# A change to a kernel

A Trainium2 kernel in raw Bass. Each change is traced through the code before it is run; then its result is given, and at the end why.

## The inputs

From the reference program:

~~~python
kernel_name = 'mk_perceiver_d1_seqx_r8_4521a3'
~~~

The reference program's inputs, by name, type and shape:

~~~text
x: float32 [1, 128, 512]
ctx_4096: float32 [1, 2048, 512]
L0_xattn_Wq: float32 [512, 4096]
L0_xattn_Wk: float32 [512, 1024]
L0_xattn_Wv: float32 [512, 1024]
L0_xattn_Wo: float32 [4096, 512]
L0_xattn_q_norm_w: float32 [128]
L0_xattn_k_norm_w: float32 [128]
L0_attn_in_proj_w: float32 [10304, 512]
L0_attn_conv_weight: float32 [6144, 4]
L0_attn_conv_bias: float32 [6144]
L0_attn_dt_bias: float32 [64]
L0_attn_A_log: float32 [64]
L0_attn_D: float32 [64]
L0_attn_norm_weight: float32 [4096]
L0_attn_out_proj_w: float32 [512, 4096]
L0_ffn_weight: float32 [512, 512]
L0_ffn_bias: float32 [512]
L0_ffn_lora_A: float32 [3, 16, 512]
L0_ffn_lora_B: float32 [3, 512, 16]
L0_ffn_lora_start_indices: int32 [4]
~~~

## The kernel

This version passes the check below. Parts that the changes do not touch are left out, as marked.

~~~python
from contextlib import ExitStack
import numpy as np
import concourse.bass as bass
from concourse import mybir
F32 = mybir.dt.float32
F32R = mybir.dt.float32r
I32 = mybir.dt.int32
ALU = mybir.AluOpType
ACT = mybir.ActivationFunctionType
AX = mybir.AxisListType
P = 128
Q = 128
CTX = 2048
KV = CTX + Q
DM = 512
DC = DM // P
HD = 128
HEADS, GROUPS = 32, 8
HPG = HEADS // GROUPS
TILES = KV // P
CHUNK = 512
CHUNKS = CTX // CHUNK
PARTS = CHUNKS + 1
SCORE_BANKS = 7
KT_BATCH = 4
KT_BATCHES = -(-TILES // KT_BATCH)
KN_SLOTS = 2 * KT_BATCH
RMS_EPS = 1e-6
MH, MP, MN, MG = 64, 64, 128, 8
MI = MH * MP
GW = MI // MG
GH = MH // MG
CONV = MI + 2 * MG * MN
TAPS = 4
XBC_TILES = CONV // P
X_TILES = MI // P
BLK = 512
BC_BLKS = 2 * MG * MN // BLK
TPB = BLK // P
LN_EPS = 1e-5
ADAPTERS, RANK = 3, 16
AR = ADAPTERS * RANK
def perceiver_program(nc, x, ctx_t, wq, wkv, wo, q_norm, k_norm, w_xbc, w_gate, w_dt, conv_w, conv_b,
                      dt_bias, a_log, d_skip, norm_w, w_out, ffn_w, ffn_b, lora_a, lora_b, starts, picks, out):
    st = ExitStack()
    with st:
        def sem(name):
            return st.enter_context(nc.semaphore(name))
        def sb(name, shape, dt=F32):
            return st.enter_context(nc.sbuf_tensor(name, shape, dt))
# ... lines 51 to 66 left out
        bank = [st.enter_context(nc.psum_tensor(f"bank{n}", [P, 512], F32)) for n in range(8)]
        at = ExitStack()
        def asb(name, shape, dt=F32):
            return at.enter_context(nc.sbuf_tensor(name, shape, dt))
# ... lines 71 to 119 left out
        after = sb("after", [P, P], F32R)
# ... lines 121 to 189 left out
        kn_ok = sem("kn_ok")
        v_hi_ok = sem("v_hi_ok")
        v_lo_ok = sem("v_lo_ok")
        k_tp = sem("k_tp")
        kt_hi_ok = sem("kt_hi_ok")
        kt_lo_ok = sem("kt_lo_ok")
        p_tp = sem("p_tp")
        pt_hi_ok = sem("pt_hi_ok")
# ... lines 198 to 204 left out
        pool_step = sem("pool_step")
        act_step = sem("act_step")
        w_in_in = [sem(f"w_in_in{n}") for n in range(8)]
        small2_in = sem("small2_in")
        norm_in = sem("norm_in")
        ffn_in = sem("ffn_in")
        xnt_ok = sem("xnt_ok")
        xnt_hi_ok = sem("xnt_hi_ok")
        xnt_lo_ok = sem("xnt_lo_ok")
        wg_hi_ok = sem("wg_hi_ok")
        wg_lo_ok = sem("wg_lo_ok")
        dt_done = sem("dt_done")
        blk_done = sem("blk_done")
        tap0_ok = sem("tap0_ok")
        taps_ok = sem("taps_ok")
        conv_ok = sem("conv_ok")
        x_tp = sem("x_tp")
        xs_ok = sem("xs_ok")
        gate_ok = sem("gate_ok")
        gatew_ok = sem("gatew_ok")
        sp_act = sem("sp_act")
        sp_dve = sem("sp_dve")
        dt_ok = sem("dt_ok")
        cb_done = sem("cb_done")
        gm_ok = sem("gm_ok")
        seg_ok = sem("seg_ok")
        seg_lo_ok = sem("seg_lo_ok")
        a_split = sem("a_split")
        seg_done = sem("seg_done")
        dec_ok = sem("dec_ok")
        mix_ok = sem("mix_ok")
        dtx_ok = sem("dtx_ok")
        xd_ok = sem("xd_ok")
        y_done = sem("y_done")
        y_ok = sem("y_ok")
        g_ms_ok = sem("g_ms_ok")
        g_rs_ok = sem("g_rs_ok")
        yn_ok = sem("yn_ok")
        y_tp = sem("y_tp")
        yt_ok = sem("yt_ok")
        op_done = sem("op_done")
        res_final = sem("res_final")
        la_done = sem("la_done")
        lt_ok = sem("lt_ok")
        ffn_done = sem("ffn_done")
        fin_ok = sem("fin_ok")
        out_done = sem("out_done")
        LOOPED = GROUPS - 2
        SMALL_LOADS, FFN_LOADS = 6, 6
        BIG = [("bc", n) for n in range(BC_BLKS)]
        for t in range(MG + 3):
            BIG += [("x", t), ("gate", t)] if t < MG else []
            BIG += [("out", t - 3)] if t >= 3 else []
        N_SC = HPG * CHUNKS
        N_EX = HPG * PARTS
        HALF = CHUNK // 2
        HALVES = CTX // HALF
        block = st.enter_context(nc.Block())
        q_bank, out_bank, key_bank = bank[2], bank[6], bank[7]
        def exp_bank(more, j):
            return bank[j % 2] if more else bank[2 + j % 4]
        def pt(more, j):
            if more or j % 4 < 2:
                return pt_hi[j % 2][:, :], pt_lo[j % 2][:, :]
            return wq_hi[:, j % 2, :], wq_lo[:, j % 2, :]
        FIRST_KV_BANKS = (1, 3, 4, 5, 6)
        def kv_bank(p, j):
            return bank[FIRST_KV_BANKS[j % 5]] if isinstance(p, int) and p == 0 else bank[3 + j % 3]
        def wo_bank(h):
            return bank[5 + h % 2]
        SCORE_ORDER = [1, 2, 0] + list(range(3, HPG * CHUNKS))
        EARLY = 5
        def exps_before(n):
            return n // CHUNKS * PARTS + n % CHUNKS + 1
        def big_buffer(kind, k):
            return w_in[BIG.index((kind, k)) % 8]
        def conv_tile(c, t):
            return X_TILES + TPB * c + t if c < BC_BLKS else TPB * (c - BC_BLKS) + t
        def conv_bank(c):
            return bank[(2, 3, 6, 0)[c]] if c < BC_BLKS else bank[2]
        def blocks_to(kind, k):
            at = BIG.index((kind, k))
            return sum(name != "out" for name, _ in BIG[:at + 1])
        def batch_tiles(b):
            return range(KT_BATCH * b, min(KT_BATCH * b + KT_BATCH, TILES))
        FILL = (14, 16, 10)
        @block.sync
        def _(sp):
            sp.dma_start(wkv_raw[:, :, :], wkv[0]).then_inc(wkv_in, 16)
            for n in range(HALVES):
                sp.dma_start(probs[:, :, n * HALF:(n + 1) * HALF], ctx_t[:, :, n * HALF:(n + 1) * HALF])\
                    .then_inc(ctx_in[n], 16)
                if n == 1:
                    sp.dma_start(res[:, :], x).then_inc(x_in, 16)
                if n == 3:
                    sp.dma_start(wx_raw[:, :, :], wq[0]).then_inc(wx_in, 16)
                    sp.dma_start(qkw[:, 0:1], q_norm).then_inc(small_in, 16)
                    sp.dma_start(qkw[:, 1:2], k_norm).then_inc(small_in, 16)
            for dst, src in ((wdt[:, :, :], w_dt), (cw[:, :, :], conv_w), (cb[:, :], conv_b),
                             (dtb[:, :], dt_bias.broadcast_to([P, MH])), (alog[:, :], a_log.broadcast_to([P, MH])),
                             (dskip[:, :], d_skip.broadcast_to([P, MH]))):
                sp.dma_start(dst, src).then_inc(small2_in, 16)
            sp.wait_ge(wq_ok, 1)
            sp.dma_start(wx_raw[:, :, :], wq[1]).then_inc(wx_in, 16)
            def load(dst, src, g, done):
                src = src[g] if isinstance(g, int) else src[bass.ds(g, 1)].rearrange("g p c n -> p (g c) n")
                sp.dma_start(dst[:, :, :], src).then_inc(done, 16)
            def group(i, more, more_q):
                if more:
                    sp.wait_ge(wkv_ok, i + 1)
                    load(wkv_raw, wkv, i + 1, wkv_in)
                    sp.wait_ge(wq_ok, i + 2)
                else:
                    sp.wait_ge(wo_ok, i)
                load(wx_raw, wo, i, wx_in)
                if more_q:
                    sp.wait_ge(wo_ok, i + 1)
                    load(wx_raw, wq, i + 2, wx_in)
            with sp.Fori(0, LOOPED) as i:
                group(i, True, True)
            group(LOOPED, True, False)
            group(LOOPED + 1, False, False)
            sp.wait_ge(kv_done, TILES * GROUPS)
            sources = {"bc": lambda k: w_xbc[MG + k], "x": lambda k: w_xbc[k], "gate": lambda k: w_gate[k],
                       "out": lambda k: w_out[k]}
            def load_big(m):
                kind, k = BIG[m]
                if m >= 8:
                    kind_before, k_before = BIG[m - 8]
                    if kind_before == "out":
                        sp.wait_ge(op_done, k_before + 1)
                    elif kind_before == "gate":
                        sp.wait_ge(wg_lo_ok, DC * (k_before + 1))
                    else:
                        sp.wait_ge(blk_done, blocks_to(kind_before, k_before))
                sp.dma_start(w_in[m % 8][:, :, :], sources[kind](k)).then_inc(w_in_in[m % 8], 16)
# ... lines 341 to 354 left out
        def _(pool):
            steps = [0]
            def link(ins):
                steps[0] += 1
                ins.then_inc(pool_step, 1)
                pool.wait_ge(pool_step, steps[0])
# ... lines 361 to 368 left out
            def layernorm_root(n):
                pool.wait_ge(ln_var, n)
                nc.gpsimd.tensor_tensor(rstd[:, :], mv[:, 1:2], neghalf[:, 0:1], ALU.pow).then_inc(ln_rs, 1)
            def flat(t):
                return t[:, :, :].rearrange("p c n -> p (c n)")
            def split_wkv(p):
                pool.wait_ge(wkv_in, p * 16 + 16)
                pool.wait_ge(kv_done, p * TILES)
                r, h, l = flat(wkv_raw), flat(wkv_hi), flat(wkv_lo)
                nc.gpsimd.tensor_tensor(h, r, zero1[:, 0:1].broadcast_to([P, DC * 2 * HD]), ALU.add).then_inc(wkv_hi_ok, 1)
                pool.wait_ge(wkv_hi_ok, p + 1)
                nc.gpsimd.tensor_tensor(l, r, h, ALU.subtract).then_inc(wkv_ok, 1)
            def lo_quarter(hi_ok, count, k, hi, lo, done):
                pool.wait_ge(hi_ok, count + (k + 1))
                part = nc.gpsimd.tensor_tensor(lo[:, k, :], wx_raw[:, k, :], hi[:, k, :], ALU.subtract)
                if k == 3:
                    part.then_inc(done, 1)
            def key_root(p, j):
                pool.wait_ge(k_ms_ok, p * TILES + (j + 1))
                nc.gpsimd.tensor_tensor(k_rs[:, j:j + 1], k_ms[:, j:j + 1], rms_eps[:, 0:1], ALU.add).then_inc(k_rs_ok, 1)
                pool.wait_ge(k_rs_ok, p * (2 * TILES) + (2 * j + 1))
                nc.gpsimd.tensor_tensor(k_rs[:, j:j + 1], k_rs[:, j:j + 1], neghalf[:, 0:1], ALU.pow).then_inc(k_rs_ok, 1)
            def query_root(p):
                pool.wait_ge(q_ms_ok, p + 1)
                nc.gpsimd.tensor_tensor(q_rs[:, :], q_ms[:, :], inv_hd[:, :], ALU.mult).then_inc(q_rs_ok, 1)
                pool.wait_ge(q_rs_ok, p * 3 + 1)
                nc.gpsimd.tensor_tensor(q_rs[:, :], q_rs[:, :], rms_eps[:, :], ALU.add).then_inc(q_rs_ok, 1)
                pool.wait_ge(q_rs_ok, p * 3 + 2)
                nc.gpsimd.tensor_tensor(q_rs[:, :], q_rs[:, :], neghalf[:, 0:HPG], ALU.pow).then_inc(q_rs_ok, 1)
# ... lines 398 to 406 left out
            def group(i, more, more_q):
                if more:
                    split_wkv(i + 1)
                for j in range(TILES):
                    if more:
                        key_root(i + 1, j)
                        if j == 2:
                            query_root(i + 1)
                    if 3 <= j < 7:
                        lo_quarter(wo_hi_ok, i * 4, j - 3, wo_hi, wo_lo, wo_ok)
                    if 13 <= j and more_q:
                        lo_quarter(wq_hi_ok, i * 4 + 8, j - 13, wq_hi, wq_lo, wq_ok)
            with pool.Fori(0, LOOPED) as i:
# ... lines 420 to 431 left out
            def segments_lo(g):
                if g >= 2:
                    pool.wait_ge(seg_done, 2 * (g - 1))
                nc.gpsimd.tensor_tensor(seg_lo[g % 2][:, :, :],
                                        a_lo[:, g * GH:(g + 1) * GH].unsqueeze(2).broadcast_to([P, GH, P]),
                                        upto[:, :].unsqueeze(1).broadcast_to([P, GH, P]), ALU.mult).then_inc(seg_lo_ok, 1)
            def group_inputs(g):
                x3 = xs[:, g * GW:(g + 1) * GW].rearrange("p (h d) -> p h d", h=GH)
                pool.wait_ge(xs_ok, g + 1)
                if g >= 2:
                    pool.wait_ge(y_done, g - 1)
                    pool.wait_ge(y_ok, g - 1)
                nc.gpsimd.tensor_tensor(dtx[g % 2][:, :].rearrange("p (h d) -> p h d", h=GH), x3,
                                        dt[:, g * GH:(g + 1) * GH].unsqueeze(2).broadcast_to([P, GH, MP]),
                                        ALU.mult).then_inc(dtx_ok, 1)
                nc.gpsimd.tensor_tensor(xd[g % 2][:, :].rearrange("p (h d) -> p h d", h=GH), x3,
                                        dskip[:, g * GH:(g + 1) * GH].unsqueeze(2).broadcast_to([P, GH, MP]),
                                        ALU.mult).then_inc(xd_ok, 1)
            def group_root(g):
                r = slice(g, g + 1)
                pool.wait_ge(g_ms_ok, g + 1)
                link(nc.gpsimd.tensor_scalar(g_rs[:, r], g_ms[:, r], 1.0 / GW, LN_EPS, ALU.mult, ALU.add))
                nc.gpsimd.tensor_tensor(g_rs[:, r], g_rs[:, r], neghalf[:, 0:1], ALU.pow).then_inc(g_rs_ok, 1)
            def gate_lo(g, chunks):
                w = big_buffer("gate", g)
                for k in chunks:
                    pool.wait_ge(wg_hi_ok, DC * g + k + 1)
                    nc.gpsimd.tensor_tensor(wg_lo[:, k, :], w[:, k, :], wg_hi[:, k, :], ALU.subtract).then_inc(wg_lo_ok, 1)
            gate_lo(0, range(DC))
            for t in range(MG + 2):
                if 1 <= t <= MG:
                    group_inputs(t - 1)
                if t < MG:
                    segments_lo(t)
                if t + 1 < MG:
                    gate_lo(t + 1, range(2))
                if t >= 2:
                    group_root(t - 2)
                if t + 1 < MG:
                    gate_lo(t + 1, range(2, DC))
            layernorm_root(3)
        @block.scalar
        def _(act):
            def hi_part(dst, src, done):
                nc.scalar.activation(dst, src, ACT.Copy).then_inc(done, 1)
            def key_squares(p, j):
                act.wait_ge(kv_done, p * TILES + (j + 1))
                if not (isinstance(p, int) and j == 0):
                    act.wait_ge(k_ms_ok, p * TILES + j)
                nc.scalar.activation(junk[:, :], kv_bank(p, j)[:, 0:HD], ACT.Square, scale=HD ** -0.5,
                                     accum_out=k_ms[:, j:j + 1]).then_inc(k_ms_ok, 1)
            def values_hi(p, j):
                hi_part(v_hi[:, j, :], kv_bank(p, j)[:, HD:2 * HD], v_hi_ok)
            def keys_hi(p, b):
                t = batch_tiles(b)
                act.wait_ge(k_tp, p * KT_BATCHES + (b + 1))
                hi_part(kt_hi[:, t.start * P:t.stop * P], key_bank[:, 0:len(t) * P], kt_hi_ok)
            def queries_raw(p):
                act.wait_ge(q_done, p + 1)
                nc.scalar.activation(q_raw[:, :, :].rearrange("p h d -> p (h d)"), q_bank[:, :], ACT.Copy)\
                    .then_inc(q_raw_ok, 1)
            def queries_hi(p):
                act.wait_ge(qt_ok, p + 1)
                hi_part(qt_hi[:, :], q_tmp[:, :, :].rearrange("p h d -> p (h d)"), qt_hi_ok)
            def exps_hi(i, j, more):
                act.wait_ge(p_tp, i * TILES + (j + 1))
                slots = 2 if more else 4
                if j >= slots:
                    act.wait_ge(pv_done, i * TILES + (j - slots + 1))
                hi_part(pt(more, j)[0], exp_bank(more, j)[:, :], pt_hi_ok)
            def hi_quarter(k, hi, done):
                hi_part(hi[:, k, :], wx_raw[:, k, :], done)
            def context_hi(n):
                act.wait_ge(ctx_in[n], 16)
                hi_part(kv_hi[:, :, n * HALF:(n + 1) * HALF], probs[:, :, n * HALF:(n + 1) * HALF], ctx_hi_ok)
            act.wait_ge(wkv_in, 16)
            hi_part(wkv_hi[:, :, :], wkv_raw[:, :, :], wkv_hi_ok)
            context_hi(0)
            context_hi(1)
            for j in range(TILES):
                if j == 12:
                    queries_raw(0)
                key_squares(0, j)
                values_hi(0, j)
                if j % 2 == 0 and j // 2 + 2 < HALVES:
                    context_hi(j // 2 + 2)
                if j == 3:
                    act.wait_ge(ln_tp, 1)
                    hi_part(kv_hi[:, :, CTX:KV], bank[0][:, :].rearrange("p (c n) -> p c n", c=DC), xt_hi_ok)
                if j >= 6 and (j - 6) % KT_BATCH == 0:
                    keys_hi(0, (j - 6) // KT_BATCH)
                if j == 16:
                    queries_hi(0)
                if j in (3, 5, 7, 8):
                    if j == 3:
                        act.wait_ge(wx_in, 16)
                    hi_quarter((3, 5, 7, 8).index(j), wq_hi, wq_hi_ok)
            keys_hi(0, 3)
            keys_hi(0, 4)
            act.wait_ge(wx_in, 32)
            for k in range(4):
                hi_quarter(k, wq_hi, wq_hi_ok)
            def group(i, more, more_q):
                for h in range(HPG):
                    act.wait_ge(max_ok, i * HPG + (h + 1))
                    for c in range(PARTS):
                        if c < CHUNKS:
                            src, dst = bank[(CHUNKS * h + c) % SCORE_BANKS][:, :], probs[:, h, c * CHUNK:(c + 1) * CHUNK]
                        else:
                            src, dst = key_bank[:, h * P:(h + 1) * P], probs[:, h, CTX:KV]
                        nc.scalar.activation(dst, src, ACT.Exp, bias=neg_max[:, h:h + 1],
                                             accum_out=part_sum[:, h, c:c + 1]).then_inc(exp_ok, 1)
                if more:
                    queries_raw(i + 1)
                exps_hi(i, 0, more)
                if more:
                    key_squares(i + 1, 0)
                for j in range(TILES):
                    if j + 1 < TILES:
                        exps_hi(i, j + 1, more)
                        if more:
                            key_squares(i + 1, j + 1)
                    if more or j + 1 == TILES:
                        act.wait_ge(pv_done, i * TILES + (j + 1))
                    if j + 1 == TILES:
                        hi_part(o_hi[:, :], out_bank[:, :], o_hi_ok)
                    if more:
                        if j >= 1:
                            act.wait_ge(kn_ok, i * TILES + (TILES + j + 1))
                        if j + 1 == TILES:
                            keys_hi(i + 1, 4)
                        values_hi(i + 1, j)
                        if j == 7:
                            queries_hi(i + 1)
                        if j in (5, 9, 13, 15):
                            keys_hi(i + 1, 3 if j == 15 else (j - 5) // KT_BATCH)
                    if 1 <= j <= 4:
                        if j == 1:
                            act.wait_ge(wx_in, i * 32 + (48 if more else 32))
                            act.wait_ge(wo_done, i * HPG + 1)
                        hi_quarter(j - 1, wo_hi, wo_hi_ok)
                    if more_q and 11 <= j <= 14:
                        if j == 11:
                            act.wait_ge(wx_in, i * 32 + 64)
                            act.wait_ge(q_done, i + 2)
                        hi_quarter(j - 11, wq_hi, wq_hi_ok)
            with act.Fori(0, LOOPED) as i:
                group(i, True, True)
            group(LOOPED, True, False)
            group(LOOPED + 1, False, False)
            act.wait_ge(small2_in, 16 * SMALL_LOADS)
            act.wait_ge(res_ok, HPG * GROUPS + 1)
            nc.scalar.activation(neg_a[:, :], alog[:, :], ACT.Exp).then_inc(sp_act, 1)
            act.wait_ge(ln_tp, 2)
            nc.scalar.activation(xnt[:, :, :].rearrange("p c n -> p (c n)"), bank[0][:, :], ACT.Copy).then_inc(xnt_ok, 1)
            hi_part(xnt_hi[:, :, :].rearrange("p c n -> p (c n)"), bank[0][:, :], xnt_hi_ok)
            act.wait_ge(sp_dve, 2)
            nc.scalar.activation(sp_t[:, 2, :], sp_t[:, 1, :], ACT.Exp).then_inc(sp_act, 1)
            act.wait_ge(sp_dve, 3)
            nc.scalar.activation(sp_t[:, 4, :], sp_t[:, 3, :], ACT.Ln).then_inc(sp_act, 1)
            def last_tap(c):
                act.wait_ge(blk_done, blocks_to("bc", c) if c < BC_BLKS else blocks_to("x", c - BC_BLKS))
                if c >= 2:
                    act.wait_ge(conv_ok, c - 1)
                for t in range(TPB):
                    k = conv_tile(c, t)
                    last = nc.scalar.activation(cacc[c % 2][:, t, :], conv_bank(c)[:, t * P:(t + 1) * P], ACT.Identity,
                                                scale=cw[:, k, TAPS - 1:TAPS], bias=cb[:, k:k + 1])
                last.then_inc(tap0_ok, 1)
            def conv_silu(c):
                act.wait_ge(taps_ok, c + 1)
                if c < BC_BLKS:
                    dst = bc_t[:, TPB * c:TPB * (c + 1), :]
                else:
                    g = c - BC_BLKS
                    if g >= 2:
                        act.wait_ge(x_tp, g - 1)
                    dst = xc_t[g % 2][:, :, :]
                nc.scalar.activation(dst, cacc[c % 2][:, :, :], ACT.Silu).then_inc(conv_ok, 1)
            def gate_hi(g):
                m = BIG.index(("gate", g))
                act.wait_ge(w_in_in[m % 8], 16 * (m // 8 + 1))
                if g >= 1:
                    act.wait_ge(blk_done, blocks_to("gate", g - 1))
                for k in range(DC):
                    hi_part(wg_hi[:, k, :], w_in[m % 8][:, k, :], wg_hi_ok)
            def gate_silu(g):
                act.wait_ge(blk_done, blocks_to("gate", g))
                if g >= 2:
                    act.wait_ge(gatew_ok, g - 1)
                nc.scalar.activation(sg[g % 2][:, :], bank[3][:, :], ACT.Silu).then_inc(gate_ok, 1)
# ... lines 623 to 627 left out
            for t in range(MG + 3):
# ... lines 629 to 632 left out
                if 1 <= t <= MG:
                    g = t - 1
                    for half in range(2):
                        act.wait_ge(seg_done, 2 * g + half + 1)
                        if g >= 2 and half == 0:
                            act.wait_ge(y_done, g - 1)
                        nc.scalar.activation(dec[g % 2][:, 4 * half:4 * half + 4, :].rearrange("p h n -> p (h n)"),
# ... lines 640 to 666 left out
        def _(dve):
            steps = [0]
            def link(ins):
                steps[0] += 1
                ins.then_inc(dve_step, 1)
                dve.wait_ge(dve_step, steps[0])
            def lo_part(dst, src, hi, done):
                nc.vector.tensor_tensor(dst, src, hi, ALU.subtract).then_inc(done, 1)
            def layernorm(n):
                link(nc.vector.bn_stats(stats[:, :], res[:, :]))
                link(nc.vector.bn_aggr(mv[:, :], stats[:, :]))
                nc.vector.tensor_scalar(mv[:, 1:2], mv[:, 1:2], LN_EPS, None, ALU.add).then_inc(ln_var, 1)
                dve.wait_ge(ln_rs, n)
                nc.vector.tensor_scalar(xn[:, :], res[:, :], mv[:, 0:1], rstd[:, 0:1], ALU.subtract, ALU.mult)\
                    .then_inc(ln_out, 1)
            def keys_normed(p, j):
                dve.wait_ge(k_rs_ok, p * (2 * TILES) + (2 * j + 2))
                if j >= KN_SLOTS:
                    dve.wait_ge(k_tp, p * KT_BATCHES + (j // KT_BATCH - 1))
                nc.vector.tensor_scalar(kn[:, j % KN_SLOTS, :], kv_bank(p, j)[:, 0:HD], k_rs[:, j:j + 1], None, ALU.mult)\
                    .then_inc(kn_ok, 1)
            def values_lo(p, j):
                dve.wait_ge(v_hi_ok, p * TILES + (j + 1))
                lo_part(v_lo[:, j, :], kv_bank(p, j)[:, HD:2 * HD], v_hi[:, j, :], v_lo_ok)
            def keys_lo(p, b):
                t = batch_tiles(b)
                s = slice(t.start * P, t.stop * P)
                dve.wait_ge(kt_hi_ok, p * KT_BATCHES + (b + 1))
                lo_part(kt_lo[:, s], key_bank[:, 0:len(t) * P], kt_hi[:, s], kt_lo_ok)
            def queries_squares(p):
                dve.wait_ge(q_raw_ok, p + 1)
                nc.vector.tensor_tensor(q_tmp[:, :, :], q_raw[:, :, :], q_raw[:, :, :], ALU.mult).then_inc(q_sq_ok, 1)
                dve.wait_ge(q_sq_ok, p + 1)
                nc.vector.tensor_reduce(q_ms[:, :], q_tmp[:, :, :], AX.X, ALU.add).then_inc(q_ms_ok, 1)
            def queries_normed(p):
                dve.wait_ge(q_rs_ok, p * 3 + 3)
                nc.vector.tensor_tensor(q_tmp[:, :, :], q_raw[:, :, :], q_rs[:, :].unsqueeze(2).broadcast_to([P, HPG, HD]),
                                        ALU.mult).then_inc(qn_ok, 1)
            def queries_weighted(p):
                dve.wait_ge(q_tp, p + 1)
                nc.vector.tensor_scalar(q_tmp[:, :, :].rearrange("p h d -> p (h d)"), q_bank[:, :], qkw[:, 2:3], None,
                                        ALU.mult).then_inc(qt_ok, 1)
            def queries_lo(p):
                dve.wait_ge(qt_hi_ok, p + 1)
                lo_part(qt_lo[:, :], q_tmp[:, :, :].rearrange("p h d -> p (h d)"), qt_hi[:, :], qt_lo_ok)
            def exps_lo(i, j, more):
                hi, lo = pt(more, j)
                dve.wait_ge(pt_hi_ok, i * TILES + (j + 1))
                lo_part(lo, exp_bank(more, j)[:, :], hi, pt_lo_ok)
            dve.sem_inc(res_ok, 1)
            link(nc.vector.memset(res_odd[:, :], 0.0))
            def context_lo(n):
                s = slice(n * HALF, (n + 1) * HALF)
                dve.wait_ge(ctx_hi_ok, n + 1)
                lo_part(kv_lo[:, :, s], probs[:, :, s], kv_hi[:, :, s], ctx_lo_ok)
            dve.wait_ge(wkv_hi_ok, 1)
            lo_part(wkv_lo[:, :, :], wkv_raw[:, :, :], wkv_hi[:, :, :], wkv_ok)
            context_lo(0)
            context_lo(1)
            dve.wait_ge(x_in, 16)
            dve.wait_ge(const_ok, 5)
            layernorm(1)
            for j in range(TILES):
                if j == 12:
                    queries_squares(0)
                values_lo(0, j)
                if j >= 1:
                    keys_normed(0, j - 1)
                if j % 2 == 0 and j // 2 + 2 < HALVES:
                    context_lo(j // 2 + 2)
                if j == 3:
                    dve.wait_ge(xt_hi_ok, 1)
                    lo_part(kv_lo[:, :, CTX:KV], bank[0][:, :].rearrange("p (c n) -> p c n", c=DC), kv_hi[:, :, CTX:KV],
                            xt_lo_ok)
                if j == 7:
                    dve.wait_ge(small_in, 32)
                    link(nc.vector.tensor_scalar(qkw[:, 2:3], qkw[:, 0:1], qkw[:, 1:2], float(HD) ** -0.5,
                                                 ALU.mult, ALU.mult))
                if j >= 6 and (j - 6) % KT_BATCH == 0:
                    keys_lo(0, (j - 6) // KT_BATCH)
                if j == 13:
                    queries_normed(0)
                if j == 16:
                    queries_weighted(0)
                if j == 16:
                    queries_lo(0)
            keys_normed(0, TILES - 1)
            keys_lo(0, 3)
            def chunk_maximum(i, n):
                dve.wait_ge(scores, i * N_SC + (SCORE_ORDER.index(n) + 1))
                nc.vector.tensor_reduce(part_max[:, n // CHUNKS, n % CHUNKS:n % CHUNKS + 1], bank[n % SCORE_BANKS][:, :],
                                        AX.X, ALU.max).then_inc(part_max_ok, 1)
            def latents_maxima(i):
                dve.wait_ge(last_scores, i + 1)
                nc.vector.tensor_reduce(part_max[:, :, CHUNKS], key_bank[:, :].rearrange("p (h n) -> p h n", h=HPG),
                                        AX.X, ALU.max).then_inc(part_max_ok, 1)
            def head_maximum(i, h):
                dve.wait_ge(part_max_ok, i * (N_SC + 1) + (CHUNKS * (h + 1) + 1))
                nc.vector.tensor_reduce(neg_max[:, h:h + 1], part_max[:, h, :], AX.X, ALU.max, negate=True)\
                    .then_inc(max_ok, 1)
            chunk_maximum(0, SCORE_ORDER[0])
            keys_lo(0, 4)
            for n in SCORE_ORDER[1:CHUNKS]:
                chunk_maximum(0, n)
            latents_maxima(0)
            head_maximum(0, 0)
            chunk_maximum(0, EARLY - 1)
            def group(i, more):
                for h in range(1, HPG):
                    for n in range(max(CHUNKS * h, EARLY), CHUNKS * (h + 1)):
                        chunk_maximum(i, n)
                    head_maximum(i, h)
                exps_lo(i, 0, more)
                for j in range(TILES):
                    if j + 1 < TILES:
                        exps_lo(i, j + 1, more)
                    if j == 2:
                        dve.wait_ge(exp_ok, i * N_EX + N_EX)
                        nc.vector.tensor_reduce(row_sum[:, :], part_sum[:, :, :], AX.X, ALU.add).then_inc(sum_ok, 1)
                        dve.wait_ge(sum_ok, i + 1)
                        nc.vector.reciprocal(inv_sum[:, :], row_sum[:, :]).then_inc(inv_ok, 1)
                    if j + 1 == TILES:
                        if more:
                            keys_normed(i + 1, j)
                            for n in SCORE_ORDER[:2]:
                                chunk_maximum(i + 1, n)
                            keys_lo(i + 1, 4)
                        dve.wait_ge(o_hi_ok, i + 1)
                        lo_part(o_lo[:, :], out_bank[:, :], o_hi[:, :], o_lo_ok)
                    if more:
                        values_lo(i + 1, j)
                        if j == 0:
                            keys_normed(i + 1, 0)
                        if j + 1 < TILES - 1:
                            keys_normed(i + 1, j + 1)
                        if j == 1:
                            queries_squares(i + 1)
                        if j == 3:
                            queries_normed(i + 1)
                        if j == 6:
                            queries_weighted(i + 1)
                        if j == 8:
                            queries_lo(i + 1)
                        if j in (5, 9, 13, 15):
                            keys_lo(i + 1, 3 if j == 15 else (j - 5) // KT_BATCH)
                if more:
                    chunk_maximum(i + 1, SCORE_ORDER[2])
                    chunk_maximum(i + 1, SCORE_ORDER[3])
                    latents_maxima(i + 1)
                    head_maximum(i + 1, 0)
                for h in range(HPG):
                    if h == 2 and more:
                        chunk_maximum(i + 1, EARLY - 1)
                    to = (res, res_odd)[h % 2]
                    dve.wait_ge(wo_done, i * HPG + (h + 2))
                    dve.wait_ge(res_ok, i * HPG + h)
                    if h == 0:
                        dve.wait_ge(inv_ok, i + 1)
                    nc.vector.scalar_tensor_tensor(out=to[:, :], in0=wo_bank(h)[:, :], scalar=inv_sum[:, h:h + 1],
                                                   in1=to[:, :], op0=ALU.mult, op1=ALU.add).then_inc(res_ok, 1)
            with dve.Fori(0, LOOPED) as i:
                group(i, True)
            group(LOOPED, True)
            group(LOOPED + 1, False)
            dve.wait_ge(res_ok, HPG * GROUPS + 1)
            link(nc.vector.tensor_tensor(res[:, :], res[:, :], res_odd[:, :], ALU.add))
            layernorm(2)
            dve.wait_ge(small2_in, 16 * SMALL_LOADS)
            dve.wait_ge(dt_done, 1)
            X, NA, E, U, L, T = (sp_t[:, k, :] for k in range(6))
            nc.vector.tensor_tensor(X, bank[1][:, 0:MH], dtb[:, :], ALU.add).then_inc(sp_dve, 1)
            dve.wait_ge(sp_dve, 1)
            nc.vector.scalar_tensor_tensor(out=NA, in0=X, scalar=-1.0, in1=X, op0=ALU.mult, op1=ALU.min).then_inc(sp_dve, 1)
            dve.wait_ge(sp_act, 2)
            nc.vector.tensor_scalar(U, E, 1.0, None, ALU.add).then_inc(sp_dve, 1)
            dve.wait_ge(sp_dve, 3)
            link(nc.vector.tensor_scalar(T, U, -1.0, None, ALU.add))
            link(nc.vector.tensor_scalar(NA, T, 0.0, None, ALU.is_equal))
            link(nc.vector.tensor_tensor(T, T, NA, ALU.add))
            link(nc.vector.reciprocal(T, T))
            link(nc.vector.tensor_tensor(T, T, E, ALU.mult))
            dve.wait_ge(sp_act, 3)
            link(nc.vector.tensor_tensor(T, T, L, ALU.mult))
            link(nc.vector.tensor_tensor(NA, NA, E, ALU.mult))
            link(nc.vector.tensor_tensor(T, T, NA, ALU.add))
            nc.vector.scalar_tensor_tensor(out=dt[:, :], in0=X, scalar=zero1[:, 0:1], in1=T, op0=ALU.max, op1=ALU.add)\
                .then_inc(dt_ok, 1)
            dve.wait_ge(dt_ok, 1)
            nc.vector.scalar_tensor_tensor(out=a_dt[:, :], in0=dt[:, :], scalar=-1.0, in1=neg_a[:, :],
                                           op0=ALU.mult, op1=ALU.mult).then_inc(dt_ok, 1)
            dve.wait_ge(dt_ok, 2)
            nc.vector.tensor_copy(a_hi[:, :], a_dt[:, :]).then_inc(a_split, 1)
            dve.wait_ge(a_split, 1)
            lo_part(a_lo[:, :], a_dt[:, :], a_hi[:, :], a_split)
            def other_taps(c):
                dve.wait_ge(tap0_ok, c + 1)
                for back in range(1, TAPS):
                    for t in range(TPB):
                        k = conv_tile(c, t)
                        last = nc.vector.scalar_tensor_tensor(
                            out=cacc[c % 2][:, t, back:Q], in0=conv_bank(c)[:, t * P:(t + 1) * P - back],
                            scalar=cw[:, k, TAPS - 1 - back:TAPS - back], in1=cacc[c % 2][:, t, back:Q],
                            op0=ALU.mult, op1=ALU.add)
                    if back + 1 < TAPS:
                        link(last)
                last.then_inc(taps_ok, 1)
            def segments_hi(g):
                if g >= 2:
                    dve.wait_ge(seg_done, 2 * (g - 1))
                nc.vector.tensor_tensor(seg_hi[g % 2][:, :, :],
                                        a_hi[:, g * GH:(g + 1) * GH].unsqueeze(2).broadcast_to([P, GH, P]),
                                        upto[:, :].unsqueeze(1).broadcast_to([P, GH, P]), ALU.mult).then_inc(seg_ok, 1)
            dve.wait_ge(xnt_hi_ok, 1)
            flat = "p c n -> p (c n)"
            lo_part(xnt_lo[:, :, :].rearrange(flat), bank[0][:, :], xnt_hi[:, :, :].rearrange(flat), xnt_lo_ok)
            for c in range(BC_BLKS):
                other_taps(c)
            dve.wait_ge(const_ok, 7)
            for t in range(MG + 2):
                if t < MG:
                    other_taps(BC_BLKS + t)
                    segments_hi(t)
                if t == 0:
                    for half in range(2):
                        dve.wait_ge(cb_done, half + 1)
                        nc.vector.tensor_tensor(gm[:, 4 * half:4 * half + 4, :],
# ... lines 893 to 931 left out
            dve.wait_ge(la_done, 1)
            nc.vector.tensor_scalar(lt[:, :], bank[1][0:AR, 0:Q], lmask[:, 0:1], None, ALU.mult).then_inc(lt_ok, 1)
            dve.wait_ge(ffn_done, 1)
            nc.vector.tensor_tensor(fin[:, :], bank[2][:, :], res[:, :], ALU.add).then_inc(fin_ok, 1)
        @block.tensor
        def _(pe):
            def split_product(dst, a_hi, a_lo, b_hi, b_lo, start, stop):
                nc.tensor.matmul(dst, a_hi, b_hi, start=start, stop=False)
                nc.tensor.matmul(dst, a_hi, b_lo, start=False, stop=False)
                return nc.tensor.matmul(dst, a_lo, b_hi, start=False, stop=stop)
            def keep_clock(n):
                for _ in range(n):
                    nc.tensor.matmul(bank[7][:, 0:P], ident[:, :], ident[:, :], start=True, stop=True)
            def rows_transposed(n):
                pe.wait_ge(ln_out, n)
                for c in range(DC):
                    last = nc.tensor.transpose(bank[0][:, c * P:(c + 1) * P], xn[:, c * P:(c + 1) * P], ident[:, :])
                last.then_inc(ln_tp, 1)
            def queries():
                for c in range(DC):
                    last = split_product(q_bank[:, :], kv_hi[:, c, CTX:KV], kv_lo[:, c, CTX:KV], wq_hi[:, c, :], wq_lo[:, c, :],
                                         c == 0, c == DC - 1)
                last.then_inc(q_done, 1)
            def queries_transposed(p):
                pe.wait_ge(qn_ok, p + 1)
                for h in range(HPG):
                    last = nc.tensor.transpose(q_bank[:, h * P:(h + 1) * P], q_tmp[:, h, :], ident[:, :])
                last.then_inc(q_tp, 1)
            def keys_values(p, j):
                banks = 5 if isinstance(p, int) and p == 0 else 3
                if j >= banks:
                    pe.wait_ge(v_lo_ok, p * TILES + (j - banks + 1))
                    pe.wait_ge(kn_ok, p * TILES + (j - banks + 1))
                t = slice(j * P, (j + 1) * P)
                for c in range(DC):
                    last = split_product(kv_bank(p, j)[:, 0:2 * HD], kv_hi[:, c, t], kv_lo[:, c, t], wkv_hi[:, c, :], wkv_lo[:, c, :],
                                         c == 0, c == DC - 1)
                last.then_inc(kv_done, 1)
            def keys_transposed(p, b):
                t = batch_tiles(b)
                pe.wait_ge(kn_ok, p * TILES + t.stop)
                if b >= 1:
                    pe.wait_ge(kt_lo_ok, p * KT_BATCHES + b)
                for k, j in enumerate(t):
                    last = nc.tensor.transpose(key_bank[:, k * P:(k + 1) * P], kn[:, j % KN_SLOTS, :], ident[:, :])
                last.then_inc(k_tp, 1)
            pe.sem_inc(wo_done, 1)
            pe.wait_ge(const_ok, 5)
            keep_clock(FILL[0])
            for j in range(TILES):
                if j == 0:
                    pe.wait_ge(wkv_ok, 1)
                if j == 3:
                    rows_transposed(1)
                if j < CTX // P and j % 2 == 0:
                    pe.wait_ge(ctx_lo_ok, j // 2 + 1)
                if j == 12:
                    pe.wait_ge(wq_ok, 1)
                    pe.wait_ge(xt_lo_ok, 1)
                    queries()
                if j == 15:
                    queries_transposed(0)
                keys_values(0, j)
                if j >= 6 and (j - 6) % KT_BATCH == 0:
                    keys_transposed(0, (j - 6) // KT_BATCH)
            keys_transposed(0, 3)
            def chunk_scores(i, n):
                h, c = n // CHUNKS, n % CHUNKS
                s, k = slice(h * P, (h + 1) * P), slice(c * CHUNK, (c + 1) * CHUNK)
                split_product(bank[n % SCORE_BANKS][:, :], qt_hi[:, s], qt_lo[:, s], kt_hi[:, k], kt_lo[:, k], True, True)\
                    .then_inc(scores, 1)
            def latents_scores(p):
                pe.wait_ge(kt_lo_ok, p * KT_BATCHES + KT_BATCHES)
                for h in range(HPG):
                    s = slice(h * P, (h + 1) * P)
                    last = split_product(key_bank[:, s], qt_hi[:, s], qt_lo[:, s], kt_hi[:, CTX:KV], kt_lo[:, CTX:KV], True, True)
                last.then_inc(last_scores, 1)
            pe.wait_ge(qt_lo_ok, 1)
            pe.wait_ge(kt_lo_ok, 3)
            chunk_scores(0, SCORE_ORDER[0])
            keys_transposed(0, 4)
            pe.wait_ge(v_lo_ok, TILES)
            for n in SCORE_ORDER[1:CHUNKS]:
                chunk_scores(0, n)
            latents_scores(0)
            chunk_scores(0, EARLY - 1)
            def group(i, more):
                def exps_transposed(j):
                    if j == 0:
                        pe.wait_ge(exp_ok, i * N_EX + exps_before(14 if more else 12))
                    elif j == 1:
                        if more:
                            pe.wait_ge(exp_ok, i * N_EX + exps_before(15))
                    elif j == (2 if more else 4):
                        pe.wait_ge(exp_ok, i * N_EX + N_EX)
                    slots = 2 if more else 4
                    if j >= slots:
                        pe.wait_ge(pt_lo_ok, i * TILES + (j - slots + 1))
                    for h in range(HPG):
                        last = nc.tensor.transpose(exp_bank(more, j)[:, h * P:(h + 1) * P],
                                                   probs[:, h, j * P:(j + 1) * P], ident[:, :])
                    last.then_inc(p_tp, 1)
                for n in range(EARLY, N_SC):
                    if n == 5:
                        pe.wait_ge(res_ok, i * HPG)
                    elif n == 6:
                        pe.wait_ge(res_ok, i * HPG + 1)
                    elif n >= SCORE_BANKS:
                        pe.wait_ge(exp_ok, i * N_EX + exps_before(n - SCORE_BANKS))
                    chunk_scores(i, n)
                if more:
                    pe.wait_ge(wq_ok, i + 2)
                    pe.wait_ge(exp_ok, i * N_EX + exps_before(9))
                    queries()
                    pe.wait_ge(wkv_ok, i + 2)
                    pe.wait_ge(exp_ok, i * N_EX + exps_before(10))
                    keys_values(i + 1, 0)
                    pe.wait_ge(exp_ok, i * N_EX + exps_before(11))
                    keys_values(i + 1, 1)
                exps_transposed(0)
                exps_transposed(1)
                if more:
                    keys_values(i + 1, 2)
                else:
                    exps_transposed(2)
                ahead = 1 if more else 3
                for j in range(TILES):
                    if (j >= 1 or not more) and j + ahead < TILES:
                        exps_transposed(j + ahead)
                    if more and j in (5, 9, 13):
                        keys_transposed(i + 1, (j - 5) // KT_BATCH)
                    if more and j == 5:
                        queries_transposed(i + 1)
                    if more and j == TILES - 1:
                        keys_transposed(i + 1, 3)
                        pe.wait_ge(qt_lo_ok, i + 2)
                        for n in SCORE_ORDER[:2]:
                            chunk_scores(i + 1, n)
                    pe.wait_ge(pt_lo_ok, i * TILES + (j + 1))
                    split_product(out_bank[:, :], v_hi[:, j, :], v_lo[:, j, :], *pt(more, j),
                                  j == 0, j == TILES - 1).then_inc(pv_done, 1)
                    if more and 1 <= j < TILES - 2:
                        keys_values(i + 1, j + 2)
                if more:
                    chunk_scores(i + 1, SCORE_ORDER[2])
                    keys_transposed(i + 1, 4)
                    pe.wait_ge(v_lo_ok, i * TILES + (2 * TILES - 1))
                    pe.wait_ge(kn_ok, i * TILES + (2 * TILES - 1))
                    chunk_scores(i + 1, SCORE_ORDER[3])
# ... lines 1081 to 1083 left out
                for h in range(HPG):
                    s = slice(h * P, (h + 1) * P)
                    if h == 2 and more:
                        pe.wait_ge(v_lo_ok, i * TILES + 2 * TILES)
                        chunk_scores(i + 1, EARLY - 1)
                    if h >= 2:
                        pe.wait_ge(res_ok, i * HPG + h)
# ... lines 1091 to 1096 left out
            def product(dst, lhs, rhs):
                for c in range(DC):
                    last = nc.tensor.matmul(dst, lhs(c), rhs(c), start=c == 0, stop=c == DC - 1)
                return last
# ... lines 1101 to 1105 left out
            def big(kind, k):
                m = BIG.index((kind, k))
                pe.wait_ge(w_in_in[m % 8], 16 * (m // 8 + 1))
                return w_in[m % 8]
            def conv_block(c):
                w = big("bc", c) if c < BC_BLKS else big("x", c - BC_BLKS)
                if c == BC_BLKS - 1:
                    pe.wait_ge(xnt_lo_ok, 1)
                if c >= BC_BLKS:
                    pe.wait_ge(taps_ok, 1 if c == BC_BLKS else c)
                for t in range(TPB):
                    s = slice(t * P, (t + 1) * P)
                    last = product(conv_bank(c)[:, s], lambda k: w[:, k, s], lambda k: xnt[:, k, :])
                last.then_inc(blk_done, 1)
            for c in range(BC_BLKS):
                conv_block(c)
            for t in range(MG + 3):
# ... lines 1123 to 1184 left out
                if t >= 3:
# ... lines 1186 to 1188 left out
                    for k in range(TPB):
                        last = nc.tensor.matmul(bank[7][:, :], yt[g % 2][:, k, :], w[:, k, :],
                                                start=g == 0 and k == 0, stop=g == MG - 1 and k == TPB - 1)
                    last.then_inc(op_done, 1)
            pe.wait_ge(res_final, 1)
# ... lines 1194 to 1202 left out
def kernel(**inputs):
    from concourse import bacc
    from concourse.bass_utils import run_bass_kernel_spmd
    def a(name):
        return np.asarray(inputs[name])
    def chunks(m):
        return np.ascontiguousarray(m.reshape(-1, P, m.shape[1]).transpose(1, 0, 2))
    def column_blocks(m, width):
        return np.ascontiguousarray(m.reshape(m.shape[0] // P, P, -1, width).transpose(2, 1, 0, 3))
# ... lines 1212 to 1240 left out
    for name, v in arrays.items():
        given[f"in_{name}"] = np.ascontiguousarray(v)
        args.append(nc.dram_tensor(f"in_{name}", v.shape, mybir.dt.from_np(v.dtype), kind="ExternalInput").ap())
    args.append(nc.dram_tensor("layer_out", (Q, DM), F32, kind="ExternalOutput").ap())
# ... lines 1245 to 1248 left out
~~~

## The check

Each version is built for the chip and then run in the instruction-level simulator with its race detector on. The run must end, and the outputs must be finite and agree with the reference within bounds. A version can fail by a data race, a semaphore race, a deadlock, NaN or inf, wrong values, a read of memory that it has not written, or a refusal by the build. The simulator fills memory that was never written with NaN and refuses most reads of bytes that still belong to an earlier tile. The race detector takes semaphore waits and drains, with what follows from them, as order. Queue order serves between TensorE's matmuls and transposes, except in the row-tile case below; on another engine it does not order a compute instruction's write after an earlier compute instruction's read, whatever the distance. It also counts as data races, when nothing orders them, two engines on one PSUM bank and 32-partition quadrant, reads included; two matmuls from different row tiles of one tiling mode into one bank and quadrant; and two Pool instructions in which different Q7 cores both read or both write the same 16 partitions, the cores being counted from each operand's start partition. A wait on an engine's compute instruction covers its earlier compute instructions. Most reads of SBUF or PSUM bytes last written under another tensor's name are refused, padding included.

## Change 1, to the kernel above

~~~diff
--- before.py
+++ after.py
@@ -267,7 +267,7 @@
             if more or j % 4 < 2:
                 return pt_hi[j % 2][:, :], pt_lo[j % 2][:, :]
             return wq_hi[:, j % 2, :], wq_lo[:, j % 2, :]
-        FIRST_KV_BANKS = (1, 3, 4, 5, 6)
+        FIRST_KV_BANKS = (4, 5, 6, 1, 3)
         def kv_bank(p, j):
             return bank[FIRST_KV_BANKS[j % 5]] if isinstance(p, int) and p == 0 else bank[3 + j % 3]
         def wo_bank(h):
@@ -511,6 +511,8 @@
             for j in range(TILES):
                 if j == 12:
                     queries_raw(0)
+                if j == 15:
+                    queries_hi(0)
                 key_squares(0, j)
                 values_hi(0, j)
                 if j % 2 == 0 and j // 2 + 2 < HALVES:
@@ -520,8 +522,6 @@
                     hi_part(kv_hi[:, :, CTX:KV], bank[0][:, :].rearrange("p (c n) -> p c n", c=DC), xt_hi_ok)
                 if j >= 6 and (j - 6) % KT_BATCH == 0:
                     keys_hi(0, (j - 6) // KT_BATCH)
-                if j == 16:
-                    queries_hi(0)
                 if j in (3, 5, 7, 8):
                     if j == 3:
                         act.wait_ge(wx_in, 16)
@@ -729,6 +729,10 @@
             for j in range(TILES):
                 if j == 12:
                     queries_squares(0)
+                if j == 15:
+                    queries_weighted(0)
+                if j == 16:
+                    queries_lo(0)
                 values_lo(0, j)
                 if j >= 1:
                     keys_normed(0, j - 1)
@@ -746,10 +750,6 @@
                     keys_lo(0, (j - 6) // KT_BATCH)
                 if j == 13:
                     queries_normed(0)
-                if j == 16:
-                    queries_weighted(0)
-                if j == 16:
-                    queries_lo(0)
             keys_normed(0, TILES - 1)
             keys_lo(0, 3)
             def chunk_maximum(i, n):
@@ -815,8 +815,6 @@
                     latents_maxima(i + 1)
                     head_maximum(i + 1, 0)
                 for h in range(HPG):
-                    if h == 2 and more:
-                        chunk_maximum(i + 1, EARLY - 1)
                     to = (res, res_odd)[h % 2]
                     dve.wait_ge(wo_done, i * HPG + (h + 2))
                     dve.wait_ge(res_ok, i * HPG + h)
@@ -824,6 +822,8 @@
                         dve.wait_ge(inv_ok, i + 1)
                     nc.vector.scalar_tensor_tensor(out=to[:, :], in0=wo_bank(h)[:, :], scalar=inv_sum[:, h:h + 1],
                                                    in1=to[:, :], op0=ALU.mult, op1=ALU.add).then_inc(res_ok, 1)
+                if more:
+                    chunk_maximum(i + 1, EARLY - 1)
             with dve.Fori(0, LOOPED) as i:
                 group(i, True)
             group(LOOPED, True)
@@ -994,7 +994,6 @@
                 keys_values(0, j)
                 if j >= 6 and (j - 6) % KT_BATCH == 0:
                     keys_transposed(0, (j - 6) // KT_BATCH)
-            keys_transposed(0, 3)
             def chunk_scores(i, n):
                 h, c = n // CHUNKS, n % CHUNKS
                 s, k = slice(h * P, (h + 1) * P), slice(c * CHUNK, (c + 1) * CHUNK)
@@ -1007,8 +1006,10 @@
                     last = split_product(key_bank[:, s], qt_hi[:, s], qt_lo[:, s], kt_hi[:, CTX:KV], kt_lo[:, CTX:KV], True, True)
                 last.then_inc(last_scores, 1)
             pe.wait_ge(qt_lo_ok, 1)
-            pe.wait_ge(kt_lo_ok, 3)
+            pe.wait_ge(kt_lo_ok, 2)
+            pe.wait_ge(v_lo_ok, TILES - 3)
             chunk_scores(0, SCORE_ORDER[0])
+            keys_transposed(0, 3)
             keys_transposed(0, 4)
             pe.wait_ge(v_lo_ok, TILES)
             for n in SCORE_ORDER[1:CHUNKS]:
~~~

### Trace

1. Hunks in order.
 - `FIRST_KV_BANKS` goes from (1,3,4,5,6) to (4,5,6,1,3). It remaps the PSUM banks of the prologue's 17 key/value tiles.
 - ACT: `queries_hi(0)` moves from late in j=16 to the top of j=15 (`qt_ok`, `q_tmp`, `qt_hi`).
 - DVE: `queries_weighted(0)` moves from j=16 to the top of j=15, and `queries_lo(0)` to the top of j=16 (`q_tp`, `q_bank`, `q_tmp`, `qt_lo`).
 - DVE `group`: `chunk_maximum(i + 1, EARLY - 1)` moves from h=2 to after the h loop (bank 4, `part_max`, `scores`).
 - PE: `keys_transposed(0, 3)` moves to after `chunk_scores(0, 1)`. The wait before that chunk goes from `kt_lo_ok` 3 to 2, and `v_lo_ok` >= 14 is added.

2. Bank remap. With j%5, tiles 0..4 use banks 4,5,6,1,3, a middle trip j=8 uses bank 1, and tiles 12..16 use banks 6,1,3,4,5. Reuse stays at distance five. `keys_values(0, 5)` waits `v_lo_ok` >= 1 and `kn_ok` >= 1, so tile 0 has left bank 4. `keys_values(0, 16)` waits for 12 of each, so tile 11 has left bank 5. The ACT readers are covered as well: `values_lo` waits `v_hi_ok`, and `values_hi` follows `key_squares` on ACT. The printed prologue otherwise uses bank 0 (`rows_transposed`), bank 2 (`q_bank`) and bank 7. No bank is doubled.

3. First scores. `SCORE_ORDER` starts 1, 2, 0, 3, and `chunk_scores(0, 1)` writes `bank[1]`, last holding tile 13. Is tile 13 evacuated? `pe.wait_ge(v_lo_ok, TILES - 3)` is 14, which is `values_lo(0, 13)`. That alone does not cover `keys_normed(0, 13)`, which DVE issues in iteration 14 after `values_lo(0, 14)`. The suspicion is a PE write beside a DVE read of bank 1.

4. Two lines before it is `pe.wait_ge(qt_lo_ok, 1)`. Its increment comes from `queries_lo(0)` at the top of DVE iteration 16. By then iteration 15 has been issued, with `keys_normed(0, 14)`, and iteration 14 with `keys_normed(0, 13)`. A wait on an engine's compute instruction covers its earlier compute instructions, so both reads of tile 13 on DVE are ordered, and through `v_hi_ok` both on ACT. Tiles 14, 15 and 16 sit in banks 3, 4 and 5, not bank 1.

5. Operands of that chunk. c=1 reads `kt_hi`/`kt_lo` columns 512..1023, which are tiles 4..7, batch 1. `kt_lo_ok` >= 2 covers batches 0 and 1, and each `keys_lo` waits `kt_hi_ok`. Later writes for batches 2..4 go to other columns. `qt_hi` is ordered through `queries_lo`'s wait on `qt_hi_ok`.

6. The other early chunks. `keys_transposed(0, 3)` waits `kn_ok` 16 and `kt_lo_ok` 3. `keys_transposed(0, 4)` waits `kn_ok` 17 and `kt_lo_ok` 4. Then `v_lo_ok` 17.
 - Chunk 2 needs batch 2, and its bank 2 was last read by `queries_weighted`, before `qt_lo`.
 - Chunk 0 uses bank 0; its readers `hi_part(kv_hi…)` and the `xt_lo_ok` subtract are from j=3.
 - Chunk 3 needs batch 3 (`kt_lo_ok` 4) and bank 3, where tile 14 is gone.
 - Chunk 4 uses bank 4, tile 15; both tile counts are 17.
 - In group 0, chunk 5 uses bank 5 (tile 16) and chunk 6 bank 6 (tile 12). These are covered too.

7. `key_bank` and `kn` with the delayed transpose. Batch 3 reads `kn` slots 4..7. `keys_normed(0, 16)` writes slot 0, last read by batch 2, and waits `k_tp` >= 16//4-1 = 3. Slots 4..7 are written next by `keys_normed(1, 4)`, which DVE reaches after `keys_lo(0, 3)` has waited `kt_hi_ok` 4, hence `k_tp` 4. Bank 7 is rewritten only after `kt_lo_ok` 3. Both close.

8. Does the delayed transpose close a cycle? DVE `keys_lo(0, 3)` waits on ACT `keys_hi(0, 3)`, which waits `k_tp` 4. PE needs `qt_lo_ok` 1, `kt_lo_ok` 2 and then 3, `v_lo_ok` 14 and `kn_ok` 16 for that. DVE gives all of them by `keys_normed(0, 15)` in iteration 16, ahead of `keys_lo(0, 3)`. `chunk_maximum(0, 1)` comes after, and its score is already issued. No cycle here.

9. Query moves. The chain is `qn_ok` (DVE j=13), PE `queries_transposed(0)` at j=15, `queries_weighted` at DVE j=15, `queries_hi` at ACT j=15, `queries_lo` at DVE j=16. Could ACT stall key squares that Pool needs first? The Pool prologue lines are left out. However, PE issues `queries_transposed(0)` before `keys_values(0, 15)`, so `key_squares(0, 15)`, waiting `kv_done` 16, already depended on `qn_ok`. DVE's `values_lo(0, 15)` likewise already depended on `q_tp`. The only added link for ACT is `qt_ok` from DVE's j=15 top, whose predecessors need ACT only to j=14. `keys_lo(0, 2)` at DVE j=14 needs ACT's `keys_hi(0, 2)` at j=14 and PE's batch 2, which needs `kn_ok` 12. The order holds.

10. Data of the query moves. `queries_weighted` overwrites `q_tmp` after `q_tp`, so PE's reads are over. `qkw[:, 2:3]` is linked at j=7. `queries_lo` and `queries_hi` only read `q_tmp`, which is next written in group 0 by `queries_squares(1)`. That comes after waits on scores whose PE instructions waited on `qt_lo_ok`, which itself followed `qt_hi_ok`. Closed.

11. Moved `chunk_maximum(i+1, 4)`. Before it, DVE has counted chunks 1, 2, 0, 3 plus latents, five increments of `part_max_ok`; it remains the sixth. `head_maximum(i+1, 1)` waits (i+1)*17+9, still after chunks 4..7. Its `scores` wait is (i+1)*16+5, met by PE's issue at h=2, where PE needs `v_lo_ok` and `res_ok` only. For i=0 the residual at h=2 waits `wo_done` 4, and PE's h=2 needs `res_ok` 2, which DVE h=0 gives. No wait of PE's on `res_ok` depends on the maximum.

12. Bank 4 afterwards. The next write there is chunk 11, waiting `exps_before(4)` = 6, an exponent that ACT starts only after `max_ok` for head 1. That maximum follows `chunk_maximum(i+1, 4)` through `part_max_ok`, so DVE's later read is finished. ACT's own read of bank 4 is behind the same `max_ok`. `part_max[:, 1, 0]` was last read by `head_maximum(i, 1)`, long ordered by `exp_ok` and now further away. For i=6 (`group(LOOPED, True)`) the sixth count belongs to group 7; `group(LOOPED+1, False)` adds no further one.

13. The residual sums keep `res_ok` >= 4i+h, so `res` and `res_odd` alternate as their counts require, and moving a reduction out from between them removes none of those waits. `inv_sum` is rewritten only after `sum_ok`, which covers the earlier reads on DVE.

14. Weighing. No shape, engine or allocation changes, and every removed wait has a successor that is strong enough where it is used. The riskiest new access is PE's write of bank 1 with only `v_lo_ok` 14 named; `pe.wait_ge(qt_lo_ok, 1)`, signalled after `keys_normed(0, 13)`, closes it. The forecast is that the version passes.

Verdict before the run: it passes the check (chance of passing: 93 in 100).

### Result

The version passed the check.

## Why change 1 passed

A near version failed with a data race:

~~~text
PsumBankConflict: PSUM bank conflict (core 0): PE WRITE(bank1) and the earlier DVE READ(bank1) both use PSUM bank 1, partitions 0-31, and nothing orders them: the earlier instruction is DVE instruction #57 and engine PE is only synchronized with DVE instructions through #55.
[cut]
~~~

From that version to this one:

~~~diff
--- before.py
+++ after.py
@@ -268,5 +268,5 @@
                 return pt_hi[j % 2][:, :], pt_lo[j % 2][:, :]
             return wq_hi[:, j % 2, :], wq_lo[:, j % 2, :]
-        FIRST_KV_BANKS = (1, 3, 4, 5, 6)
+        FIRST_KV_BANKS = (4, 5, 6, 1, 3)
         def kv_bank(p, j):
             return bank[FIRST_KV_BANKS[j % 5]] if isinstance(p, int) and p == 0 else bank[3 + j % 3]
@@ -1008,4 +1008,5 @@
             pe.wait_ge(qt_lo_ok, 1)
             pe.wait_ge(kt_lo_ok, 2)
+            pe.wait_ge(v_lo_ok, TILES - 3)
             chunk_scores(0, SCORE_ORDER[0])
             keys_transposed(0, 3)
~~~

The weak point is the first score product. `chunk_scores(0, SCORE_ORDER[0])` is chunk 1, so PE overwrites bank 1 while the prologue's last key/value tiles may still be in use.

With `FIRST_KV_BANKS = (4, 5, 6, 1, 3)`, bank 1 last holds tile 13. Its last DVE reader, `keys_normed(0, 13)`, is issued in iteration 14. `pe.wait_ge(qt_lo_ok, 1)` waits on `queries_lo(0)` at the top of iteration 16. The check's rule, that a wait on an engine's compute instruction covers its earlier compute instructions, therefore orders that read.

The near version kept (1, 3, 4, 5, 6), which puts tile 15 in bank 1. Iteration 16 then issues `queries_lo(0)`, `values_lo(0, 16)`, `keys_normed(0, 15)`. The message's gap, synchronized through #55 with the reader at #57, fits that order; the pair is likely #55 = `queries_lo(0)` and #57 = `keys_normed(0, 15)`. In the original kernel `queries_lo(0)` stood after `keys_normed(0, 15)`, so the same wait covered tile 15.

The tuple decides the case. The added wait for `v_lo_ok` 14 names only `values_lo(0, 13)`, which `qt_lo_ok` already covers; either line alone was not run. The Trainium skill's PSUM page likewise requires two engines to be kept apart by bank and quadrant.

On a chip. No chip run of this version is shown, and a pass in the simulator leaves that open.

The trace in hindsight. The forecast was right. Steps 3 and 4 decided it: they saw that `v_lo_ok` 14 does not cover `keys_normed(0, 13)` and closed the gap with `qt_lo_ok` and DVE issue order. The near version's conflict on bank 1 is the same hazard, one tile assignment away. Step 9 noted the left-out Pool prologue lines, and step 11's `wo_done` argument rests partly on left-out PE lines; the pass settles for the simulator that neither causes a cycle or a race in this version.

To carry over. When a semaphore's increment is moved earlier on its engine, list the reads that used to precede it. For each PSUM bank rewritten behind that wait, work out which tile the bank last holds and whether that tile's last reader is still issued before the increment.
